# A change to a kernel

A Trainium2 kernel in raw Bass. Each change is traced through the code before it is run; then its result is given, and at the end why.

## The inputs

From the reference program:

~~~python
kernel_name = 'mk_vit_tower_postln_d1_tok_img256_r4_409163'
~~~

The reference program's inputs, by name, type and shape:

~~~text
x: float32 [8, 64, 128, 64]
L0_tok_W: float32 [64, 1152]
L0_ffn_router_w: float32 [8, 64]
L0_ffn_w1: float32 [8, 64, 64]
L0_ffn_b1: float32 [8, 64]
L0_ffn_w2: float32 [8, 64, 64]
L0_ffn_b2: float32 [8, 64]
~~~

## The kernel

This version passes the check below.

~~~python
import math
from contextlib import ExitStack
import numpy as np
import concourse.bass as bass
from concourse import mybir
F32 = mybir.dt.float32
F16 = mybir.dt.float16
BF16 = mybir.dt.bfloat16
ALU = mybir.AluOpType
ACT = mybir.ActivationFunctionType
AX = mybir.AxisListType
B, C, T, V = 8, 64, 128, 64
PATCH, STRIDE = 16, 8
NP = (T + STRIDE - PATCH) // STRIDE + 1
NM = T // STRIDE
NF = 2 * (PATCH // 2 + 1)
D = 64
E = 8
HALF = STRIDE // 2
BP = B // 2
NT = BP * NP
NTOK = 128 * NT
QC = 1024
NQ = NTOK // QC
PAIRS = NT // 2
START = (3, 8, 13)
EARLY = len(START)
LATE_SPLITS = {2: 5, 6: 6, 10: 7}
NS = NQ * NT
NC = NQ * PAIRS
SLOT_BANK = (0, 2, 6)
def slot_of(s):
    q = s // NT
    return (s - NT) % 3 if 0 < q < NQ - 1 else s % 2
def slot_before(s):
    for r in range(s - 1, -1, -1):
        if slot_of(r) == slot_of(s):
            return r
    return -1
NPAIR = E // 2
G = 8
NG = NT // G
CH = 4
NCH = G // CH
WIDE = NPAIR * 128 + E + D
XR = 3
XLEN = NM * HALF * V
CONSTS = 128 + HALF * NF + E + D + 2 * G
def constants():
    c = np.zeros((128, CONSTS + NPAIR * 128), np.float32)
    c[:, 0:128] = np.eye(128)
    for half in range(2):
        for s in range(HALF):
            for f in range(PATCH // 2 + 1):
                a = 2 * math.pi * f * (HALF * half + s) / PATCH
                c[64 * half:64 * half + 64, 128 + NF * s + f] = math.cos(a) / math.sqrt(PATCH)
                c[64 * half:64 * half + 64, 128 + NF * s + NF // 2 + f] = -math.sin(a) / math.sqrt(PATCH)
    at = 128 + HALF * NF
    c[:, at:at + E] = np.arange(E) - E
    at += E
    for row in range(128):
        c[row, at + row % 64] = 1.0
    at += D
    c[:, at:at + G] = -0.5
    c[:, at + G:at + 2 * G] = math.e
    for e in range(E):
        for part in range(2):
            c[part * E + e, CONSTS + 64 * e:CONSTS + 64 * e + 64] = 1.0
    return c
def tower(nc, x, W, router_w, w1, b1, w2, b2, consts, out):
    ctx = ExitStack()
    with ctx:
        def sb(name, shape, dt):
            return ctx.enter_context(nc.sbuf_tensor(name, shape, dt))
        def sem(name):
            return ctx.enter_context(nc.semaphore(name))
        cst = sb("cst", [128, CONSTS], F32)
        ident = cst[:, 0:128]
        dft = cst[:, 128:128 + HALF * NF].rearrange("p (s g) -> p s g", s=HALF)
        at = 128 + HALF * NF
        enum = cst[:, at:at + E]
        at += E
        both = cst[:, at:at + D]
        minus_half = cst[:, at + D:at + D + G]
        euler = cst[:, at + D + G:at + D + 2 * G]
        ident16 = sb("ident16", [128, 128], F16)
        sel = sb("sel", [2 * E, NPAIR * 128], F16)
        weff = sb("weff", [128, HALF, 128], F32)
        xedge = sb("xedge", [128, B, V], F32)
        ring = sb("ring", [128, XR * XLEN], F32)
        xring = ring[:, :].rearrange("p (r m s v) -> p r m s v", r=XR, m=NM, s=HALF)
        probs = ring[:, 0:4 * QC].rearrange("p (i q) -> p i q", i=4)
        probs_lo = ring[:, 4 * QC:6 * QC].bitcast(F16).rearrange("p (i q) -> p i q", i=4)
        sums = sb("sums", [128, B * (NM + 1) * V], F32)
        prod = sums[:, :].rearrange("p (b m c v) -> p b m c v", b=BP, m=NM + 1, c=2)
        outT = sums[:, 0:NTOK]
        wres = sums[:, (NQ - 1) * QC:(NQ - 1) * QC + 2 * WIDE].rearrange("p (i k) -> p i k", i=2)
        big = sb("big", [128, NTOK], F32)
        hilo, lohi = (big[:, i * NTOK // 2:(i + 1) * NTOK // 2].bitcast(F16) for i in range(2))
        h = sb("h", [128, NT, D], F32)
        f = sb("f", [128, NT, D], F32)
        wraw = f[0:D, 0:2 * NF, :].rearrange("o (g h) c -> o g h c", h=2)
        wdft = [h[:, NF * s:NF * s + NF, :] for s in range(3)] + [f[:, 2 * NF:3 * NF, :]]
        wpar = f[:, 3 * NF:3 * NF + 2 * HALF, :].rearrange("p (i s) o -> p i s o", i=2)
        fs = sb("fs", [128, NT, 2 * D], F16)
        sel_f = fs[0:2 * E, 0:2 * NPAIR * 128 // (2 * D), :].rearrange("p j o -> p (j o)").bitcast(F32)
        squares = sb("squares", [128, 2, G, D], F32)
        wpad = sb("wpad", [128, 128], F32)
        stat = sb("stat", [128, 8, NT], F32)
        rowsum = sb("rowsum", [128, NQ * NT], F32)
        rtmp = sb("rtmp", [128, 12, G * E], F32)
        rsmall = sb("rsmall", [128, 8, G], F32)
        wall = sb("wall", [128, WIDE], F32)
        wp = sb("wp", [128, 3, WIDE], BF16)
        w2s = sb("w2s", [128, NPAIR, D], F32)
        b1s = sb("b1s", [128, NPAIR], F32)
        hT = hilo
        combT = sb("combT", [2 * E, 2, G * 128], F16)
        late = ring[:, 0:15 * 512].rearrange("p (i t) -> p i t", t=512)
        hid, hidc, yT = late[:, 0:4], late[:, 4:8], late[:, 8:10]
        sq_o = late[:, 13, :].rearrange("p (j o) -> p j o", o=D)
        att, sq_g, sq_h = wall[:, 0:G * D].rearrange("p (j o) -> p j o", o=D), squares[:, 0], squares[:, 1]
        combine = late[:, 14, :].bitcast(F16)[:, 0:2 * G * 2 * E].rearrange("p (i j e) -> p i j e", i=2, e=2 * E)
        ps = ctx.enter_context(nc.psum_tensor("ps", [128, 4096], F32))
        def bank(i, n=1):
            return ps[:, 512 * i:512 * (i + n)]
        s_cst, s_self, s_wg, s_xe, s_w, s_w1r = (sem(n) for n in ("s_cst", "s_self", "s_wg", "s_xe", "s_w", "s_w1r"))
        s_xb = [sem(f"s_x{i}") for i in range(XR)]
        s_id16, s_zero, s_split, s_wp = (sem(n) for n in ("s_id16", "s_zero", "s_split", "s_wp"))
        s_wfold, s_weff, s_fold, s_sqf, s_wpad = (sem(n) for n in ("s_wfold", "s_weff", "s_fold", "s_sqf", "s_wpad"))
        s_prod, s_prodev, s_tr, s_h, s_pad, s_padev = (sem(n) for n in ("s_prod", "s_prodev", "s_tr", "s_h", "s_pad", "s_padev"))
        s_ss, s_rt, s_fs, s_ftr, s_ftev, s_ftev2 = (sem(n) for n in ("s_ss", "s_rt", "s_fs", "s_ftr", "s_ftev", "s_ftev2"))
        s_sc, s_pr, s_lo, s_ph, s_pv, s_oev = (sem(n) for n in ("s_sc", "s_pr", "s_lo", "s_ph", "s_pv", "s_oev"))
        (s_at, s_att, s_g, s_gsq, s_ss1, s_rn, s_gn, s_res, s_mean, s_cen, s_hsq, s_var, s_rstd, s_ln, s_hhi, s_hs,
         s_htr, s_htev, s_lg, s_gap, s_route, s_centred, s_exp, s_comb, s_ctr, s_cev, s_up, s_gelu, s_ex, s_hc, s_dn, s_yev, s_y, s_z,
         s_mean2, s_cen2, s_osq, s_var2, s_rstd2, s_fin, s_out) = (sem(n) for n in (
             "s_at", "s_att", "s_g", "s_gsq", "s_ss1", "s_rn", "s_gn", "s_res", "s_mean", "s_cen", "s_hsq", "s_var",
             "s_rstd", "s_ln", "s_hhi", "s_hs", "s_htr", "s_htev", "s_lg", "s_gap", "s_route", "s_centred", "s_exp", "s_comb", "s_ctr",
             "s_cev", "s_up", "s_gelu", "s_ex", "s_hc", "s_dn", "s_yev", "s_y", "s_z", "s_mean2", "s_cen2", "s_osq",
             "s_var2", "s_rstd2", "s_fin", "s_out"))
        s_ch = [sem(f"s_ch{i}") for i in range(2)]
        block = ctx.enter_context(nc.Block())
        def chained(eng, s, base=0):
            n = [0]
            def then(ins):
                n[0] += 1
                ins.then_inc(s, 1)
                eng.wait_ge(s, base + n[0])
            return then
        x_h = x.rearrange("b c (m h s) v -> b h c m (s v)", m=NM, h=2)
        out_t = out.rearrange("(bp b2) (v n) o -> bp b2 v n o", b2=2, n=NP)
        @block.sync
        def _(sp):
            for half in range(2):
                sp.dma_start(wraw[:, :, half, :], W.rearrange("o (g c) -> o g c", c=C)).then_inc(s_wg, 16)
            for b in range(B):
                for half in range(2):
                    if b >= XR:
                        sp.wait_ge(s_prod, b - XR + 1)
                    sp.dma_start(xring[64 * half:64 * half + 64, b % XR, :, :, :].rearrange("p m s v -> p m (s v)"),
                                 x_h[b, half]).then_inc(s_xb[b % XR], 16)
            for g in range(NG):
                sp.wait_ge(s_fin, g + 1)
                n0 = g * G % NP
                for b2 in range(2):
                    sp.dma_start(out_t[g * G // NP, b2, :, n0:n0 + G, :],
                                 h[64 * b2:64 * b2 + 64, g * G:(g + 1) * G, :]).then_inc(s_out, 16)
            sp.wait_ge(s_out, 16 * 2 * NG)
        @block.gpsimd
        def _(pool):
            pool.memset(wall[:, :], 0.0).then_inc(s_zero, 1)
            pool.wait_ge(s_zero, 1)
            for half in range(2):
                rows = slice(64 * half, 64 * half + 64)
                pool.dma_start(xedge[rows], x[:, :, T - 1, :].rearrange("b c v -> c b v")).then_inc(s_xe, 16)
                pool.dma_start(wall[rows, 0:512].rearrange("p (e k) -> p e k", e=E),
                               w1.rearrange("e d k -> d e k")).then_inc(s_w, 16)
                with nc.allow_non_contiguous_dma(reason="512 floats"):
                    pool.dma_start(wall[rows, 512:512 + E], router_w.rearrange("e d -> d e")).then_inc(s_w, 16)
                pool.dma_start(wall[half * E:half * E + E, 512 + E:], b2).then_inc(s_w, 16)
                pool.dma_start(w2s[rows], w2[half:E:2].rearrange("i k o -> k i o")).then_inc(s_w1r, 16)
                with nc.allow_non_contiguous_dma(reason="512 floats"):
                    pool.dma_start(b1s[rows], b1[half:E:2].rearrange("i k -> k i")).then_inc(s_w1r, 16)
            pool.wait_ge(s_cst, 16)
            nc.gpsimd.tensor_copy(ident16[:, :], ident).then_inc(s_id16, 1)
            pool.wait_ge(s_self, 16)
            nc.gpsimd.tensor_copy(sel[:, :], sel_f).then_inc(s_id16, 1)
            gt = nc.gpsimd.tensor_tensor
            def sl(n):
                return slice(n * G, n * G + G)
            for i in range(NG):
                pool.wait_ge(s_ss, i + 1)
                gt(stat[:, 2, sl(i)], stat[:, 1, sl(i)], minus_half, ALU.pow).then_inc(s_rt, 1)
            pool.wait_ge(s_w, 96)
            then = chained(pool, s_split)
            then(nc.gpsimd.tensor_copy(wp[:, 0, :], wall[:, :]))
            then(gt(wres[:, 0, :], wall[:, :], wp[:, 0, :], ALU.subtract))
            then(nc.gpsimd.tensor_copy(wp[:, 1, :], wres[:, 0, :]))
            then(gt(wres[:, 1, :], wres[:, 0, :], wp[:, 1, :], ALU.subtract))
            nc.gpsimd.tensor_copy(wp[:, 2, :], wres[:, 1, :]).then_inc(s_wp, 1)
            def wide(v):
                return v.unsqueeze(2).to_broadcast([128, G, D])
            def rsqrt(dst, src, n):
                return gt(stat[:, dst, sl(n)], stat[:, src, sl(n)], minus_half, ALU.pow)
            def exponential(q):
                pool.wait_ge(s_gap, q + 1)
                gt(rsmall[:, 3, :], euler, rsmall[:, 2, :], ALU.pow).then_inc(s_exp, 1)
            def centre(y):
                pool.wait_ge(s_mean, y + 1)
                gt(h[:, sl(y), :], h[:, sl(y), :], wide(stat[:, 2, sl(y)]), ALU.subtract).then_inc(s_cen, 1)
            def attention_scale(x):
                pool.wait_ge(s_ss1, x + 1)
                rsqrt(1, 0, x).then_inc(s_rn, 1)
            def residual(x):
                pool.wait_ge(s_gn, x + 1)
                gt(h[:, sl(x), :], h[:, sl(x), :], f[:, sl(x), :], ALU.add).then_inc(s_res, 1)
            def deviation(y):
                pool.wait_ge(s_var, y + 1)
                rsqrt(7, 3, y).then_inc(s_rstd, 1)
            def low_half(y):
                pool.wait_ge(s_hhi, y + 1)
                gt(fs[:, sl(y), D:2 * D], h[:, sl(y), :], fs[:, sl(y), 0:D], ALU.subtract).then_inc(s_hs, 1)
            for t in range(PAIRS):
                for i in range(EARLY):
                    at = t - START[i]
                    if at == 4:
                        attention_scale(i)
                        pool.wait_ge(s_rn, i + 1)
                        gt(f[:, sl(i), :], f[:, sl(i), :], wide(stat[:, 1, sl(i)]), ALU.mult).then_inc(s_gn, 1)
                        residual(i)
                    if at == 6 and i < EARLY - 1:
                        centre(i)
                    if at == 9 and i < EARLY - 1:
                        deviation(i)
                        pool.wait_ge(s_rstd, i + 1)
                        gt(h[:, sl(i), :], h[:, sl(i), :], wide(stat[:, 7, sl(i)]), ALU.mult).then_inc(s_ln, 1)
                    if at == 12 and i < EARLY - 1:
                        low_half(i)
                    if at == 19 and i == 0:
                        exponential(0)
            def elementwise(x, y, q, z):
                if y < NG:
                    centre(y)
                if z >= 1:
                    pool.wait_ge(s_var2, z)
                    rsqrt(7, 3, z - 1).then_inc(s_rstd2, 1)
                if x < NG:
                    attention_scale(x)
                if y < NG:
                    deviation(y)
                if q < NG:
                    exponential(q)
                if y < NG:
                    low_half(y)
                if x < NG:
                    residual(x)
                if z >= 1:
                    pool.wait_ge(s_rstd2, z)
                    gt(h[:, sl(z - 1), :], h[:, sl(z - 1), :], wide(stat[:, 7, sl(z - 1)]), ALU.mult).then_inc(s_fin, 1)
                if 0 <= z < NG:
                    pool.wait_ge(s_mean2, z + 1)
                    gt(h[:, sl(z), :], h[:, sl(z), :], wide(stat[:, 2, sl(z)]), ALU.subtract).then_inc(s_cen2, 1)
            for g in range(0, NG + 2):
                elementwise(g + 3, g + 2, g + 1, g - 1)
        @block.tensor
        def _(pe):
            mm = nc.tensor.matmul
            pe.wait_ge(s_cst, 16)
            pe.wait_ge(s_wg, 32)
            for g in range(NF):
                last = mm(ps[:, D * g:D * g + D], wraw[:, g, :, :].rearrange("o h c -> o (h c)"), ident[0:D, 0:D],
                          is_transpose=True, start=True, stop=True)
            last.then_inc(s_wfold, 1)
            pe.wait_ge(s_weff, 1)
            def products(b):
                pe.wait_ge(s_xb[b % XR], 32 * (b // XR + 1))
                if b >= 2:
                    pe.wait_ge(s_prodev, b - 1)
                for q in range(2):
                    for s in range(HALF):
                        last = mm(bank(2 * (b % 2) + q).rearrange("p (m v) -> p m v", v=V), weff[:, s, :],
                                  xring[:, b % XR, 8 * q:8 * q + 8, s, :], start=(s == 0), stop=(s == HALF - 1))
                last.then_inc(s_prod, 1)
            def tokens(i):
                bp, n0 = i // 2, 8 * (i % 2)
                pe.wait_ge(s_prodev, 2 * bp + 2)
                pe.wait_ge(s_padev, 1)
                if i >= 1:
                    pe.wait_ge(s_h, i)
                for k in range(8):
                    for s in range(2):
                        last = mm(bank(4 + s)[:, 64 * k:64 * k + 64],
                                  prod[64 * s:64 * s + 64, bp, n0 + k + s, :, :].rearrange("p c v -> p (c v)"),
                                  ident[64 * s:64 * s + 64, 64 * s:64 * s + 64], is_transpose=True, start=True, stop=True)
                last.then_inc(s_tr, 1)
            def split_transposes(i):
                pe.wait_ge(s_fs, i + 1)
                if i >= 1:
                    pe.wait_ge(s_ftev2, i)
                for k in range(8):
                    last = mm(bank(6).bitcast(F16)[:, 128 * k:128 * k + 128], fs[:, 8 * i + k, :], ident16[:, :],
                              is_transpose=True, start=True, stop=True)
                last.then_inc(s_ftr, 1)
                if i >= 1:
                    pe.wait_ge(s_ftev, i)
                for k in range(8):
                    for rows in (0, 64):
                        last = mm(bank(7).bitcast(F16)[rows:rows + 64, 128 * k:128 * k + 128],
                                  fs[:, 8 * i + k, 64 - rows:128 - rows], ident16[:, :], is_transpose=True,
                                  start=True, stop=True)
                last.then_inc(s_ftr, 1)
            for b in range(B):
                products(b)
                if b == 1:
                    pe.wait_ge(s_xe, 32)
                    pe.wait_ge(s_wpad, 1)
                    mm(bank(7).rearrange("p (b v) -> p b v", v=V), wpad[:, :], xedge[:, :, :],
                       start=True, stop=True).then_inc(s_pad, 1)
                if b >= 2:
                    tokens(b - 2)
                if b >= 4:
                    if b == 4:
                        pe.wait_ge(s_id16, 2)
                    split_transposes(b - 4)
            tokens(B - 2)
            split_transposes(4)
            tokens(B - 1)
            pe.wait_ge(s_prodev, B)
            def cross_scores(s):
                k, q0 = s % NT, s // NT * QC
                if slot_before(s) >= 0:
                    pe.wait_ge(s_pr, slot_before(s) + 1)
                for half in range(2):
                    mm(bank(SLOT_BANK[slot_of(s)] + half), hilo[:, 128 * k:128 * k + 128],
                       lohi[:, q0 + 512 * half:q0 + 512 * half + 512], start=True, stop=False, skip_group_check=True)
            def high_scores(s):
                k, q0 = s % NT, s // NT * QC
                for half, of in enumerate((hilo, lohi)):
                    rows = slice(64 * half, 64 * half + 64)
                    last = mm(bank(SLOT_BANK[slot_of(s)] + half), of[rows, 128 * k:128 * k + 128],
                              of[rows, q0 + 512 * half:q0 + 512 * half + 512], start=False, stop=True,
                              skip_group_check=True)
                last.then_inc(s_sc, 1)
            def weighted_high(c):
                pe.wait_ge(s_pr, 2 * c + 2)
                if c % PAIRS == 0 and c > 0:
                    pe.wait_ge(s_oev, c // PAIRS)
                for s in (2 * c, 2 * c + 1):
                    for half in range(2):
                        last = mm(bank(4 + half), fs[:, s % NT, :],
                                  probs[:, s % 4, :].bitcast(BF16)[:, 1024 * half + 1:1024 * half + 1024:2],
                                  start=(s % NT == 0), stop=False, skip_group_check=True)
                last.then_inc(s_ph, 1)
            def weighted_low(c):
                pe.wait_ge(s_lo, 2 * c + 2)
                for half in range(2):
                    for e in range(2):
                        s = 2 * c + e
                        last = mm(bank(4 + half)[64 * e:64 * e + 64, :], fs[:, s % NT, 0:64],
                                  probs_lo[:, s % 4, 512 * half:512 * half + 512],
                                  start=False, stop=(s % NT >= NT - 2), skip_group_check=True)
                last.then_inc(s_pv, 1)
            def attention_tokens(x, k0=0, k1=G):
                if x >= 1 and k0 == 0:
                    pe.wait_ge(s_att, x)
                for k in range(k0, k1):
                    last = mm(bank(6)[:, D * k:D * k + D], outT[:, 128 * (G * x + k):128 * (G * x + k) + 128], both,
                              start=True, stop=True)
                if k1 == G:
                    last.then_inc(s_at, 1)
            def token_transposes(y):
                pe.wait_ge(s_hs, y + 1)
                if y >= 1:
                    pe.wait_ge(s_centred, y)
                if y >= 2:
                    pe.wait_ge(s_cev, y - 1)
                for k in range(G):
                    last = mm(bank(7).bitcast(F16)[:, 128 * k:128 * k + 128], fs[:, G * y + k, :], ident16[:, :],
                              is_transpose=True, start=True, stop=True)
                last.then_inc(s_htr, 1)
            def router_logits(y):
                pe.wait_ge(s_wp, 1)
                pe.wait_ge(s_htev, y + 1)
                if y >= 1:
                    pe.wait_ge(s_cev, y)
                for k in range(G):
                    for part in range(3):
                        last = mm(bank(7)[:, E * k:E * k + E], hT[:, 128 * (G * y + k):128 * (G * y + k) + 128],
                                  wp[:, part, 512:512 + E], start=(part == 0), stop=(part == 2))
                last.then_inc(s_lg, 1)
            def combine_transposes(y):
                pe.wait_ge(s_comb, y + 1)
                pe.wait_ge(s_htev, min(y + 2, NG))
                for k in range(G):
                    last = mm(bank(7).bitcast(F16)[0:2 * E, 128 * k:128 * k + 128], combine[:, y % 2, k, :],
                              ident16[:, :], is_transpose=True, start=True, stop=True)
                last.then_inc(s_ctr, 1)
            def up(u):
                n, i = u // NPAIR, u % NPAIR
                if u >= 2:
                    pe.wait_ge(s_gelu, u - 1)
                for part in range(3):
                    last = mm(bank(u % 2), wp[:, part, 128 * i:128 * i + 128], hT[:, 512 * n:512 * n + 512],
                              start=(part == 0), stop=(part == 2))
                last.then_inc(s_up, 1)
            def beside(t):
                for i in range(EARLY):
                    at = t - START[i]
                    if at == -1:
                        attention_tokens(i)
                    if at == 12 and i == EARLY - 1:
                        attention_tokens(i + 1)
                    if at == 15 and i < EARLY - 1:
                        token_transposes(i)
                    if at == 17 and i == 0:
                        router_logits(i)
                    if at == 25 and i == 0:
                        combine_transposes(i)
                if t == PAIRS - 1:
                    pe.wait_ge(s_pr, NQ * NT - 1)
                    up(0)
                    up(1)
            for c in range(NC + 2):
                q, t = c // PAIRS, c % PAIRS
                boundary = c >= 2 and c < NC and t == 1
                if q == NQ - 1 and t >= 1 or c == NC:
                    if c == NC - PAIRS + 1:
                        pe.wait_ge(s_pr, NS - NT)
                    beside(c - 1 - (NQ - 1) * PAIRS)
                if 1 <= c < PAIRS and t - 1 in LATE_SPLITS:
                    split_transposes(LATE_SPLITS[t - 1])
                if c == 1:
                    pe.wait_ge(s_h, NG)
                if c < PAIRS and t % 4 == 0:
                    pe.wait_ge(s_ftev, t // 4 + 1)
                    pe.wait_ge(s_ftev2, t // 4 + 1)
                if boundary:
                    weighted_low(c - 2)
                if c < NC:
                    for s in (2 * c, 2 * c + 1):
                        cross_scores(s)
                    for s in (2 * c, 2 * c + 1):
                        high_scores(s)
                if c >= 2 and not boundary:
                    weighted_low(c - 2)
                if 1 <= c <= NC:
                    weighted_high(c - 1)
            pe.wait_ge(s_w1r, 64)
            def expand(u):
                n, i = u // NPAIR, u % NPAIR
                pe.wait_ge(s_cev, n // NCH + 1)
                if u >= 2:
                    pe.wait_ge(s_hc, u - 1)
                t0 = 512 * (n % NCH)
                mm(bank(2 + u % 2), sel[:, 128 * i:128 * i + 128], combT[:, n // NCH % 2, t0:t0 + 512],
                   start=True, stop=True).then_inc(s_ex, 1)
            def down(u):
                n, i = u // NPAIR, u % NPAIR
                if u == 0:
                    pe.wait_ge(s_oev, NQ)
                if i == 0 and n >= 1:
                    pe.wait_ge(s_yev, n)
                pe.wait_ge(s_hc, u + 2)
                for e in range(2):
                    last = mm(bank(4)[64 * e:64 * e + 64, :], w2s[:, i + e, :], hidc[:, (u + e) % 4, :],
                              start=(i == 0), stop=False, skip_group_check=True)
                if i == 2:
                    t0 = 512 * (n % NCH)
                    for part in range(3):
                        e = part % 2
                        last = mm(bank(4)[64 * e:64 * e + 64, :], wp[0:2 * E, part, 512 + E:],
                                  combT[:, n // NCH % 2, t0:t0 + 512], start=False, stop=(part > 0),
                                  skip_group_check=True)
                last.then_inc(s_dn, 1)
            def result(n):
                pe.wait_ge(s_yev, n + 1)
                if n >= 1:
                    pe.wait_ge(s_z, n)
                for k in range(CH):
                    last = mm(bank(5)[:, 128 * k:128 * k + 128], yT[:, n % 2, 128 * k:128 * k + 128], ident,
                              is_transpose=True, start=True, stop=True)
                last.then_inc(s_y, 1)
            for g in range(NG + 1):
                for s in range(8):
                    u = 8 * g + s
                    if 2 <= u < 8 * NG:
                        up(u)
                    if 1 <= u <= 8 * NG:
                        expand(u - 1)
                    if u >= 4 and u % 2 == 0 and u - 4 < 8 * NG:
                        down(u - 4)
                    if u >= 7 and u % 4 == 3 and (u - 7) // 4 < 2 * NG:
                        result((u - 7) // 4)
                    if s >= 4 and g + 4 < NG:
                        attention_tokens(g + 4, 2 * s - 8, 2 * s - 6)
                    if s == 7 and 0 <= g + 2 < NG:
                        token_transposes(g + 2)
                    if s == 0 and 1 <= g < NG:
                        combine_transposes(g)
                    if s == 1 and g + 1 < NG:
                        router_logits(g + 1)
        @block.scalar
        def _(act):
            a = nc.scalar.activation
            act.dma_start(cst[:, :], consts[:, 0:CONSTS]).then_inc(s_cst, 16)
            act.dma_start(sel_f, consts[0:2 * E, CONSTS:]).then_inc(s_self, 16)
            def h_squares(i):
                act.wait_ge(s_h, i + 1)
                if i >= 2:
                    act.wait_ge(s_ss, i - 1)
                a(squares[:, i % 2], h[:, G * i:G * i + G, :], ACT.Square).then_inc(s_sqf, 1)
            def split_out(i):
                act.wait_ge(s_ftr, 2 * i + 2)
                a(lohi[:, 1024 * i:1024 * i + 1024], bank(7).bitcast(F16), ACT.Copy).then_inc(s_ftev, 1)
            for b in range(B):
                act.wait_ge(s_prod, b + 1)
                a(prod[:, b // 2, 0:NM, b % 2, :], bank(2 * (b % 2), 2).rearrange("p (m v) -> p m v", v=V),
                  ACT.Copy).then_inc(s_prodev, 1)
                if b == 1:
                    act.wait_ge(s_pad, 1)
                    a(prod[:, :, NM, :, :], bank(7).rearrange("p (b c v) -> p b c v", c=2, v=V),
                      ACT.Copy).then_inc(s_padev, 1)
                if b >= 2:
                    h_squares(b - 2)
                if b >= 4:
                    split_out(b - 4)
            h_squares(B - 2)
            split_out(4)
            h_squares(B - 1)
            def sl(n):
                return slice(n * G, n * G + G)
            def attended_squared(x):
                act.wait_ge(s_g, x + 1)
                a(sq_g, f[:, sl(x), :], ACT.Square).then_inc(s_gsq, 1)
            def centred_squared(y):
                act.wait_ge(s_cen, y + 1)
                a(sq_h, h[:, sl(y), :], ACT.Square).then_inc(s_hsq, 1)
            def high_half(y):
                act.wait_ge(s_ln, y + 1)
                a(fs[:, sl(y), 0:D], h[:, sl(y), :], ACT.Copy).then_inc(s_hhi, 1)
            def transposed_out(y):
                act.wait_ge(s_htr, y + 1)
                a(hT[:, 1024 * y:1024 * y + 1024], bank(7).bitcast(F16), ACT.Copy).then_inc(s_htev, 1)
            def combine_out(g):
                act.wait_ge(s_ctr, g + 1)
                if g >= 2:
                    act.wait_ge(s_y, 2 * g - 2)
                a(combT[:, g % 2, :], bank(7).bitcast(F16)[0:2 * E, :], ACT.Copy).then_inc(s_cev, 1)
            def beside(t):
                for i in range(EARLY):
                    at = t - START[i]
                    if at == 25 and i == 0:
                        combine_out(i)
                    if at == 2:
                        attended_squared(i)
                    if at == 8 and i < EARLY - 1:
                        centred_squared(i)
                    if at == 12 and i < EARLY - 1:
                        high_half(i)
                    if at == 15 and i < EARLY - 1:
                        transposed_out(i)
            for s in range(NS):
                q, k = s // NT, s % NT
                if q == 0 and k % 2 == 0 and k // 2 - 1 in LATE_SPLITS:
                    split_out(LATE_SPLITS[k // 2 - 1])
                act.wait_ge(s_sc, s + 1)
                if s >= 4:
                    act.wait_ge(s_ph, s // 2 - 1)
                    act.wait_ge(s_lo, s - 3)
                a(probs[:, s % 4, :], bank(SLOT_BANK[slot_of(s)], 2), ACT.Exp,
                  accum_out=rowsum[:, s:s + 1]).then_inc(s_pr, 1)
                if q == NQ - 1 and k % 2:
                    beside(k // 2)
            act.wait_ge(s_w1r, 64)
            act.wait_ge(s_pv, NQ * PAIRS - 1)
            for g in range(NG + 2):
                for s in range(8):
                    u, x, y, z = 8 * g + s, g + 3, g + 2, g - 1
                    if u < 8 * NG:
                        act.wait_ge(s_up, u + 1)
                        if u >= 4:
                            act.wait_ge(s_hc, u - 3)
                        a(hid[:, u % 4, :], bank(u % 2), ACT.Gelu, bias=b1s[:, u % 4:u % 4 + 1]).then_inc(s_gelu, 1)
                    if s == 0 and 1 <= g < NG:
                        combine_out(g)
                    if u >= 6 and u % 4 == 2 and (u - 6) // 4 < 2 * NG:
                        n = (u - 6) // 4
                        act.wait_ge(s_dn, 2 * n + 2)
                        if n >= 2:
                            act.wait_ge(s_y, n - 1)
                        a(yT[:, n % 2, :], bank(4), ACT.Copy).then_inc(s_yev, 1)
                    if s == 1 and x < NG:
                        attended_squared(x)
                    if s == 1 and y < NG:
                        centred_squared(y)
                    if s == 5 and y < NG:
                        high_half(y)
                    if s == 7 and y < NG:
                        transposed_out(y)
                    if s == 0 and 0 <= z - 1 < NG:
                        act.wait_ge(s_cen2, z)
                        a(sq_o, h[:, sl(z - 1), :], ACT.Square).then_inc(s_osq, 1)
        @block.vector
        def _(dve):
            tt, ts, cp, red = nc.vector.tensor_tensor, nc.vector.tensor_scalar, nc.vector.tensor_copy, nc.vector.tensor_reduce
            stt = nc.vector.scalar_tensor_tensor
            def wide(v, n, d=D):
                return v.unsqueeze(2).to_broadcast([128, n, d])
            dve.wait_ge(s_wfold, 1)
            raw = ps[:, 0:NF * D].rearrange("p (g o) -> p g o", o=D)
            for s in range(HALF):
                tt(wdft[s], raw, wide(dft[:, s, :], NF), ALU.mult).then_inc(s_fold, 1)
            for s in range(HALF):
                dve.wait_ge(s_fold, s + 1)
                by_f = wdft[s].rearrange("p (r f) o -> p o r f", r=2)
                for odd in range(2):
                    last = red(wpar[:, odd, s, :], by_f[:, :, :, odd::2], AX.XY, ALU.add)
            last.then_inc(s_fold, 1)
            dve.wait_ge(s_fold, HALF + 1)
            tt(weff[:, :, 0:D], wpar[:, 0], wpar[:, 1], ALU.add)
            tt(weff[:, :, D:2 * D], wpar[:, 0], wpar[:, 1], ALU.subtract).then_inc(s_weff, 1)
            dve.wait_ge(s_weff, 1)
            red(wpad[:, :], weff[:, :, :].rearrange("p s k -> p k s"), AX.X, ALU.add).then_inc(s_wpad, 1)
            then = chained(dve, s_ch[0])
            def tokens_out(i):
                dve.wait_ge(s_tr, i + 1)
                red(h[:, 8 * i:8 * i + 8, :], bank(4, 2).rearrange("p (s n o) -> p n o s", s=2, o=D),
                    AX.X, ALU.add).then_inc(s_h, 1)
            def norms(i):
                sl = slice(G * i, G * i + G)
                dve.wait_ge(s_sqf, i + 1)
                then(red(stat[:, 0, sl], squares[:, i % 2], AX.X, ALU.add))
                ts(stat[:, 1, sl], stat[:, 0, sl], 1e-24, None, ALU.max).then_inc(s_ss, 1)
            def normed(i):
                sl = slice(G * i, G * i + G)
                dve.wait_ge(s_rt, i + 1)
                then(tt(f[:, sl, :], h[:, sl, :], wide(stat[:, 2, sl], G), ALU.mult))
                then(cp(fs[:, sl, 0:D], f[:, sl, :]))
                tt(fs[:, sl, D:2 * D], f[:, sl, :], fs[:, sl, 0:D], ALU.subtract).then_inc(s_fs, 1)
            def splits_out(i):
                dve.wait_ge(s_ftr, 2 * i + 1)
                cp(hilo[:, 1024 * i:1024 * i + 1024], bank(6).bitcast(F16)).then_inc(s_ftev2, 1)
            for b in range(2, B):
                tokens_out(b - 2)
                if b >= 4:
                    splits_out(b - 4)
                norms(b - 2)
                normed(b - 2)
            tokens_out(B - 2)
            splits_out(4)
            norms(B - 2)
            tokens_out(B - 1)
            normed(B - 2)
            norms(B - 1)
            normed(B - 1)
            def low_part(s):
                dve.wait_ge(s_pr, s + 1)
                if s >= 4:
                    dve.wait_ge(s_pv, s // 2 - 1)
                tt(probs_lo[:, s % 4, :], probs[:, s % 4, :], probs[:, s % 4, :].bitcast(BF16)[:, 1:2 * QC:2],
                   ALU.subtract).then_inc(s_lo, 1)
            def sums_out(q):
                dve.wait_ge(s_pv, (q + 1) * PAIRS)
                cp(outT[:, q * QC:q * QC + QC], bank(4, 2)).then_inc(s_oev, 1)
            then = chained(dve, s_ch[1])
            def shares(n0, n1):
                t = slice(n0 * G, n1 * G)
                then(red(stat[:, 4, t], rowsum[:, :].rearrange("p (q k) -> p k q", q=NQ)[:, t, :], AX.X, ALU.add))
                then(nc.vector.reciprocal(stat[:, 5, t], stat[:, 4, t]))
                then(ts(stat[:, 6, t], stat[:, 5, t], 1.0 - 0.8, None, ALU.mult))
            def sl(n):
                return slice(n * G, n * G + G)
            def attended(x):
                dve.wait_ge(s_at, x + 1)
                tt(att, bank(6).rearrange("p (j o) -> p j o", o=D), wide(stat[:, 6, sl(x)], G),
                   ALU.mult).then_inc(s_att, 1)
                dve.wait_ge(s_att, x + 1)
                stt(f[:, sl(x), :], f[:, sl(x), :], 0.8, att, ALU.mult, ALU.add).then_inc(s_g, 1)
            def attended_squares(x):
                dve.wait_ge(s_gsq, x + 1)
                then(red(stat[:, 5, sl(x)], sq_g, AX.X, ALU.add))
                ts(stat[:, 0, sl(x)], stat[:, 5, sl(x)], 1e-24, None, ALU.max).then_inc(s_ss1, 1)
            def attended_normed(x):
                dve.wait_ge(s_rn, x + 1)
                tt(f[:, sl(x), :], f[:, sl(x), :], wide(stat[:, 1, sl(x)], G), ALU.mult).then_inc(s_gn, 1)
            def mean(n, ready, done):
                dve.wait_ge(*ready)
                then(red(stat[:, 5, sl(n)], h[:, sl(n), :], AX.X, ALU.add))
                ts(stat[:, 2, sl(n)], stat[:, 5, sl(n)], 1.0 / D, None, ALU.mult).then_inc(done, 1)
            def variance(n, squares, ready, done):
                dve.wait_ge(*ready)
                then(red(stat[:, 5, sl(n)], squares, AX.X, ALU.add))
                ts(stat[:, 3, sl(n)], stat[:, 5, sl(n)], 1.0 / D, 1e-5, ALU.mult, ALU.add).then_inc(done, 1)
            def scaled(n, ready, done):
                dve.wait_ge(*ready)
                tt(h[:, sl(n), :], h[:, sl(n), :], wide(stat[:, 7, sl(n)], G), ALU.mult).then_inc(done, 1)
            def by_tile(v):
                return v.rearrange("p (t e) -> p t e", e=E)
            def R(i):
                return by_tile(rtmp[:, i, :])
            def of_tile(i):
                return wide(rsmall[:, i, :], G, E)
            numbers = enum.unsqueeze(1).to_broadcast([128, G, E])
            STEPS = 14
            ORDER = (0, 1, 2, 3, 4, 5, 6, 8, 7, 9, 10, 11, 12, 13)
            NEEDS = {1: 0, 2: 1, 3: 2, 4: 3, 5: 4, 6: 5, 7: 6, 9: 8, 10: 7, 11: 10, 12: 11, 13: 12, 14: 13}
            def logits_out(y):
                dve.wait_ge(s_lg, y + 1)
                logits = by_tile(bank(7)[:, 0:G * E])
                then(red(rsmall[:, 0, :], logits, AX.X, ALU.max))
                tt(R(0), logits, of_tile(0), ALU.subtract).then_inc(s_centred, 1)
            def route(y, step):
                if step in NEEDS:
                    dve.wait_ge(s_route, STEPS * y + ORDER.index(NEEDS[step]) + 1)
                else:
                    dve.wait_ge(s_centred, y + 1)
                if step == 0:
                    stt(R(2), R(0), 0.0, numbers, ALU.is_equal, ALU.mult).then_inc(s_route, 1)
                if step == 1:
                    red(rsmall[:, 1, :], R(2), AX.X, ALU.min).then_inc(s_route, 1)
                if step == 2:
                    tt(R(3), numbers, of_tile(1), ALU.is_equal).then_inc(s_route, 1)
                if step == 3:
                    stt(R(4), R(3), -1e30, R(0), ALU.mult, ALU.add).then_inc(s_route, 1)
                if step == 4:
                    red(rsmall[:, 2, :], R(4), AX.X, ALU.max).then_inc(s_gap, 1)
                    dve.wait_ge(s_gap, y + 1)
                    tt(R(5), R(4), of_tile(2), ALU.is_equal).then_inc(s_route, 1)
                if step == 5:
                    tt(R(6), R(5), numbers, ALU.mult).then_inc(s_route, 1)
                if step == 6:
                    red(rsmall[:, 4, :], R(6), AX.X, ALU.min).then_inc(s_route, 1)
                if step == 7:
                    tt(R(7), numbers, of_tile(4), ALU.is_equal).then_inc(s_route, 1)
                if step == 8:
                    dve.wait_ge(s_exp, y + 1)
                    ts(rsmall[:, 5, :], rsmall[:, 3, :], 1.0, None, ALU.add).then_inc(s_route, 1)
                if step == 9:
                    nc.vector.reciprocal(rsmall[:, 6, :], rsmall[:, 5, :]).then_inc(s_route, 1)
                if step == 10:
                    tt(R(8), R(7), of_tile(3), ALU.mult).then_inc(s_route, 1)
                if step == 11:
                    tt(R(9), R(8), R(3), ALU.add).then_inc(s_route, 1)
                if step == 12:
                    tt(R(10), R(9), of_tile(6), ALU.mult).then_inc(s_route, 1)
                if step == 13:
                    if y >= 2:
                        dve.wait_ge(s_ctr, y - 1)
                    cp(combine[:, y % 2, :, 0:E], R(10)).then_inc(s_route, 1)
                if step == 14:
                    tt(combine[:, y % 2, :, E:2 * E], R(10), combine[:, y % 2, :, 0:E], ALU.subtract).then_inc(s_comb, 1)
            def weigh(u):
                dve.wait_ge(s_gelu, u + 1)
                dve.wait_ge(s_ex, u + 1)
                if u >= 4:
                    dve.wait_ge(s_dn, u // 2 - 1)
                tt(hidc[:, u % 4, :], hid[:, u % 4, :], bank(2 + u % 2), ALU.mult).then_inc(s_hc, 1)
            def residual(n):
                dve.wait_ge(s_y, n + 1)
                t = slice(CH * n, CH * n + CH)
                y = bank(5).rearrange("p (j s o) -> p j s o", s=2, o=D)
                then(stt(h[:, t, :], h[:, t, :], 2.0, y[:, :, 0, :], ALU.mult, ALU.add))
                tt(h[:, t, :], h[:, t, :], y[:, :, 1, :], ALU.add).then_inc(s_z, 1)
            STEPS_OF = {1: ((), (), (0,)), 2: ((), (1,), (2,)), 3: ((), (3,), ()), 4: ((), (4,), (5,)),
                        5: ((), (6,), (8, 7)), 6: ((9, 10), (11,), ()), 7: ((), (12,), (13,))}
            def beside(t):
                for i in range(EARLY):
                    at = t - START[i]
                    if at == 0:
                        shares(i, i + 1)
                        attended(i)
                    if at == 13 and i == EARLY - 1:
                        shares(EARLY, EARLY + 1)
                        attended(EARLY)
                    if at == 3:
                        attended_squares(i)
                    if at == 6:
                        mean(i, (s_res, i + 1), s_mean)
                    if at == 9 and i < EARLY - 1:
                        variance(i, sq_h, (s_hsq, i + 1), s_var)
                    if at >= 17 and i == 0:
                        if at == 17:
                            logits_out(i)
                        for step in (ORDER + (STEPS,))[max(0, 3 * (at - 18)):max(0, 3 * (at - 18) + 3)]:
                            route(i, step)
            for s in range(NS):
                q, k = s // NT, s % NT
                if q == 0 and k % 2 == 0 and k // 2 - 1 in LATE_SPLITS:
                    splits_out(LATE_SPLITS[k // 2 - 1])
                if s == NS - NT:
                    dve.wait_ge(s_wp, 1)
                if q > 0 and k == 0:
                    sums_out(q - 1)
                low_part(s)
                if q == NQ - 1 and k % 2:
                    beside(k // 2)
            sums_out(NQ - 1)
            for g in range(NG + 3):
                for s in range(8):
                    u, x, y, q, z = 8 * g + s, g + 3, g + 2, g + 1, g - 1
                    steps = STEPS_OF.get(s, ((),) * 3) if 0 <= q < NG else ((),) * 3
                    for step in steps[0]:
                        route(q, step)
                    if 1 <= u <= 8 * NG:
                        weigh(u - 1)
                    if s == 1 and 0 <= q < NG:
                        logits_out(q)
                    if s == 0 and 1 <= g < NG:
                        route(g, STEPS)
                    for step in steps[1]:
                        route(q, step)
                    if u >= 8 and u % 4 == 0 and (u - 8) // 4 < 2 * NG:
                        residual((u - 8) // 4)
                    if s == 0 and EARLY < x < NG:
                        attended(x)
                    if s == 3 and x == EARLY:
                        shares(EARLY + 1, NG)
                    if s == 0 and 1 <= z <= NG:
                        variance(z - 1, sq_o, (s_osq, z), s_var2)
                    if s == 2 and x < NG:
                        attended_squares(x)
                    if s == 2 and 0 <= y < NG:
                        variance(y, sq_h, (s_hsq, y + 1), s_var)
                    if s == 4 and x < NG:
                        attended_normed(x)
                    if s == 4 and 0 <= y < NG:
                        scaled(y, (s_rstd, y + 1), s_ln)
                    if s == 7 and x < NG:
                        mean(x, (s_res, x + 1), s_mean)
                    if s == 5 and 0 <= z < NG:
                        mean(z, (s_z, 2 * z + 2), s_mean2)
                    for step in steps[2]:
                        route(q, step)
_INS = ["x", "L0_tok_W", "L0_ffn_router_w", "L0_ffn_w1", "L0_ffn_b1", "L0_ffn_w2", "L0_ffn_b2"]
def kernel(**inputs):
    import numpy as _np
    import concourse.bacc as _bacc
    from concourse import mybir as _mybir
    from concourse.bass_utils import run_bass_kernel_spmd as _run
    nc = _bacc.Bacc("TRN2", target_bir_lowering=False, num_devices=1)
    arrays, args = {}, []
    for name in _INS:
        a = _np.ascontiguousarray(inputs[name])
        arrays[f"in_{name}_dram"] = a
        args.append(nc.dram_tensor(f"in_{name}_dram", a.shape, _mybir.dt.from_np(a.dtype), kind="ExternalInput").ap())
    c = constants()
    arrays["consts_dram"] = c
    args.append(nc.dram_tensor("consts_dram", c.shape, _mybir.dt.from_np(c.dtype), kind="ExternalInput").ap())
    args.append(nc.dram_tensor("out_dram", (B, V * NP, D), _mybir.dt.float32, kind="ExternalOutput").ap())
    tower(nc, *args)
    r = _run(nc, [arrays], core_ids=[0])
    return r.results[0]["out_dram"]
~~~

## The check

Each version is built for the chip and then run in the instruction-level simulator with its race detector on. The run must end, and the outputs must be finite and agree with the reference within bounds. A version can fail by a data race, a semaphore race, a deadlock, NaN or inf, wrong values, a read of memory that it has not written, or a refusal by the build. The simulator fills memory that was never written with NaN and refuses most reads of bytes that still belong to an earlier tile. The race detector takes semaphore waits and drains, with what follows from them, as order. Queue order serves between TensorE's matmuls and transposes, except in the row-tile case below; on another engine it does not order a compute instruction's write after an earlier compute instruction's read, whatever the distance. It also counts as data races, when nothing orders them, two engines on one PSUM bank and 32-partition quadrant, reads included; two matmuls from different row tiles of one tiling mode into one bank and quadrant; and two Pool instructions in which different Q7 cores both read or both write the same 16 partitions, the cores being counted from each operand's start partition. A wait on an engine's compute instruction covers its earlier compute instructions. Most reads of SBUF or PSUM bytes last written under another tensor's name are refused, padding included.

## Change 1, to the kernel above

~~~diff
--- before.py
+++ after.py
@@ -90,7 +90,7 @@
         ring = sb("ring", [128, XR * XLEN], F32)
         xring = ring[:, :].rearrange("p (r m s v) -> p r m s v", r=XR, m=NM, s=HALF)
         probs = ring[:, 0:4 * QC].rearrange("p (i q) -> p i q", i=4)
-        probs_lo = ring[:, 4 * QC:6 * QC].bitcast(F16).rearrange("p (i q) -> p i q", i=4)
+        probs_lo = ring[:, 4 * QC:8 * QC].bitcast(F16).rearrange("p (i q) -> p i q", i=8)
         sums = sb("sums", [128, B * (NM + 1) * V], F32)
         prod = sums[:, :].rearrange("p (b m c v) -> p b m c v", b=BP, m=NM + 1, c=2)
         outT = sums[:, 0:NTOK]
@@ -120,7 +120,7 @@
         hid, hidc, yT = late[:, 0:4], late[:, 4:8], late[:, 8:10]
         sq_o = late[:, 13, :].rearrange("p (j o) -> p j o", o=D)
         att, sq_g, sq_h = wall[:, 0:G * D].rearrange("p (j o) -> p j o", o=D), squares[:, 0], squares[:, 1]
-        combine = late[:, 14, :].bitcast(F16)[:, 0:2 * G * 2 * E].rearrange("p (i j e) -> p i j e", i=2, e=2 * E)
+        combine = ring[:, 8 * QC:8 * QC + 512].bitcast(F16)[:, 0:2 * G * 2 * E].rearrange("p (i j e) -> p i j e", i=2, e=2 * E)
         ps = ctx.enter_context(nc.psum_tensor("ps", [128, 4096], F32))
         def bank(i, n=1):
             return ps[:, 512 * i:512 * (i + n)]
@@ -130,7 +130,7 @@
         s_wfold, s_weff, s_fold, s_sqf, s_wpad = (sem(n) for n in ("s_wfold", "s_weff", "s_fold", "s_sqf", "s_wpad"))
         s_prod, s_prodev, s_tr, s_h, s_pad, s_padev = (sem(n) for n in ("s_prod", "s_prodev", "s_tr", "s_h", "s_pad", "s_padev"))
         s_ss, s_rt, s_fs, s_ftr, s_ftev, s_ftev2 = (sem(n) for n in ("s_ss", "s_rt", "s_fs", "s_ftr", "s_ftev", "s_ftev2"))
-        s_sc, s_pr, s_lo, s_ph, s_pv, s_oev = (sem(n) for n in ("s_sc", "s_pr", "s_lo", "s_ph", "s_pv", "s_oev"))
+        s_sc, s_pr, s_lo, s_ph, s_px, s_pv, s_oev = (sem(n) for n in ("s_sc", "s_pr", "s_lo", "s_ph", "s_px", "s_pv", "s_oev"))
         (s_at, s_att, s_g, s_gsq, s_ss1, s_rn, s_gn, s_res, s_mean, s_cen, s_hsq, s_var, s_rstd, s_ln, s_hhi, s_hs,
          s_htr, s_htev, s_lg, s_gap, s_route, s_centred, s_exp, s_comb, s_ctr, s_cev, s_up, s_gelu, s_ex, s_hc, s_dn, s_yev, s_y, s_z,
          s_mean2, s_cen2, s_osq, s_var2, s_rstd2, s_fin, s_out) = (sem(n) for n in (
@@ -335,12 +335,30 @@
                        lohi[:, q0 + 512 * half:q0 + 512 * half + 512], start=True, stop=False, skip_group_check=True)
             def high_scores(s):
                 k, q0 = s % NT, s // NT * QC
-                for half, of in enumerate((hilo, lohi)):
-                    rows = slice(64 * half, 64 * half + 64)
-                    last = mm(bank(SLOT_BANK[slot_of(s)] + half), of[rows, 128 * k:128 * k + 128],
-                              of[rows, q0 + 512 * half:q0 + 512 * half + 512], start=False, stop=True,
-                              skip_group_check=True)
+                for m in (0, 64):
+                    for half, of in enumerate((hilo, lohi)):
+                        rows = slice(64 * half, 64 * half + 64)
+                        last = mm(bank(SLOT_BANK[slot_of(s)] + half)[m:m + 64, :],
+                                  of[rows, 128 * k + m:128 * k + m + 64],
+                                  of[rows, q0 + 512 * half:q0 + 512 * half + 512], start=False, stop=True,
+                                  skip_group_check=True)
                 last.then_inc(s_sc, 1)
+            def weighted_low_rows(c, swapped):
+                if swapped:
+                    pe.wait_ge(s_px, c // 2 - c // PAIRS + 1)
+                else:
+                    pe.wait_ge(s_lo, 2 * c + 2)
+                    if c >= 2:
+                        pe.wait_ge(s_pv, c // 2)
+                for e in range(2):
+                    s = 2 * c + e
+                    for r in range(2):
+                        rows, half = slice(64 * r, 64 * r + 64), 1 - r if swapped else r
+                        last = mm(bank(4 + half)[64 * e:64 * e + 64, :], fs[rows, s % NT, 0:64],
+                                  probs_lo[rows, s % 8, 512 * half:512 * half + 512],
+                                  start=False, stop=(s % NT >= NT - 2), skip_group_check=True)
+                if c % 2 == 1:
+                    last.then_inc(s_pv if swapped else s_px, 1)
             def weighted_high(c):
                 pe.wait_ge(s_pr, 2 * c + 2)
                 if c % PAIRS == 0 and c > 0:
@@ -357,9 +375,10 @@
                     for e in range(2):
                         s = 2 * c + e
                         last = mm(bank(4 + half)[64 * e:64 * e + 64, :], fs[:, s % NT, 0:64],
-                                  probs_lo[:, s % 4, 512 * half:512 * half + 512],
+                                  probs_lo[:, s % 8, 512 * half:512 * half + 512],
                                   start=False, stop=(s % NT >= NT - 2), skip_group_check=True)
-                last.then_inc(s_pv, 1)
+                if c % 2 == 1:
+                    last.then_inc(s_pv, 1)
             def attention_tokens(x, k0=0, k1=G):
                 if x >= 1 and k0 == 0:
                     pe.wait_ge(s_att, x)
@@ -422,7 +441,9 @@
                     up(1)
             for c in range(NC + 2):
                 q, t = c // PAIRS, c % PAIRS
-                boundary = c >= 2 and c < NC and t == 1
+                boundary = c >= 2 and t == 1
+                rows_of = (c - 3) // 2 if c % 2 else (c - 4) // 2
+                low_rows = rows_of >= 0 and 2 * rows_of % PAIRS != PAIRS - 2
                 if q == NQ - 1 and t >= 1 or c == NC:
                     if c == NC - PAIRS + 1:
                         pe.wait_ge(s_pr, NS - NT)
@@ -435,14 +456,16 @@
                     pe.wait_ge(s_ftev, t // 4 + 1)
                     pe.wait_ge(s_ftev2, t // 4 + 1)
                 if boundary:
+                    weighted_low(c - 3)
                     weighted_low(c - 2)
                 if c < NC:
                     for s in (2 * c, 2 * c + 1):
                         cross_scores(s)
-                    for s in (2 * c, 2 * c + 1):
-                        high_scores(s)
-                if c >= 2 and not boundary:
-                    weighted_low(c - 2)
+                for e in range(2):
+                    if c < NC:
+                        high_scores(2 * c + e)
+                    if low_rows:
+                        weighted_low_rows(2 * rows_of + e, c % 2 == 0)
                 if 1 <= c <= NC:
                     weighted_high(c - 1)
             pe.wait_ge(s_w1r, 64)
@@ -572,7 +595,8 @@
                 if q == NQ - 1 and k % 2:
                     beside(k // 2)
             act.wait_ge(s_w1r, 64)
-            act.wait_ge(s_pv, NQ * PAIRS - 1)
+            act.wait_ge(s_ph, NC - 1)
+            act.wait_ge(s_lo, NS - 2)
             for g in range(NG + 2):
                 for s in range(8):
                     u, x, y, z = 8 * g + s, g + 3, g + 2, g - 1
@@ -655,12 +679,12 @@
             normed(B - 1)
             def low_part(s):
                 dve.wait_ge(s_pr, s + 1)
-                if s >= 4:
-                    dve.wait_ge(s_pv, s // 2 - 1)
-                tt(probs_lo[:, s % 4, :], probs[:, s % 4, :], probs[:, s % 4, :].bitcast(BF16)[:, 1:2 * QC:2],
+                if s >= 8:
+                    dve.wait_ge(s_pv, (s // 2 - 4) // 2 + 1)
+                tt(probs_lo[:, s % 8, :], probs[:, s % 4, :], probs[:, s % 4, :].bitcast(BF16)[:, 1:2 * QC:2],
                    ALU.subtract).then_inc(s_lo, 1)
             def sums_out(q):
-                dve.wait_ge(s_pv, (q + 1) * PAIRS)
+                dve.wait_ge(s_pv, (q + 1) * PAIRS // 2)
                 cp(outT[:, q * QC:q * QC + QC], bank(4, 2)).then_inc(s_oev, 1)
             then = chained(dve, s_ch[1])
             def shares(n0, n1):
~~~

### Trace

**1. The hunks, in order.** Sizes: NP=16, NM=16, NT=64, QC=1024, NQ=8, PAIRS=32, NS=512, NC=256, XLEN=4096, so `ring` is 12288 floats.
- `probs_lo`: ring floats 4096..8191, 8 slots of 512 floats instead of 4.
- `combine`: moves from floats 7168.. to 8192...
- New semaphore `s_px`.
- `high_scores`: four K=64, M=64 matmuls instead of two with M=128.
- New `weighted_low_rows`: row halves into banks 4 and 5, counting `s_px` or `s_pv`.
- `weighted_low`: `s % 8`, increment only for odd c.
- PE loop: `boundary` includes c=257, with new `rows_of` and `low_rows`.
- ACT tail: `s_ph` 255 and `s_lo` 510 instead of `s_pv` 255.
- DVE: new `s_pv` counts in `low_part` and `sums_out`.

**2. Memory overlays.** Bitcasting 4096 floats gives 8192 f16 = 8×1024, so the shape fits. Slot i starts at float 4096+512i. `combine` uses 128 floats from 8192, outside `probs_lo` and `late` (0..7679). That place held x slot 2, last read by `products(5)`. DVE writes it in the last chunk of queries, long after it waited `s_pr`, which follows `s_sc`, which PE issued after every product. Slots 4..7 lie in x slot 1, last read by `products(7)`, and the same chain orders them. All bytes stay under the name "ring". `yT` lies on slots 0 and 1, and `sq_o` (6656) now lies on slot 5. Is either written too early? `yT` waits `s_dn`, and `down(0)` waits `s_oev` 8, which follows every low product. `sq_o` waits `s_cen2`, which follows `s_z` and `s_y`, later still. Closed.

**3. `high_scores`.** Half 0 uses rows 0:64 into an even bank (0, 2, 6) and half 1 uses rows 64:128 into an odd bank, for both m. Each bank sees one row tile; only the column tile changes, and the Trainium skill allows different column tiles into one bank. `of[rows, 128*k+m : +64]` gives output partitions m..m+63, so the product is unchanged. The K=128 `cross_scores` set the bits with start=True, and all four quadrants receive a stop. `s_sc` is on the last matmul, which covers the others.

**4. Which chunks get their low product, and once only?** Odd c: rows_of=(c-3)//2, chunks c-3 and c-2, unswapped. Even c: rows_of=(c-4)//2, chunks c-4 and c-3, swapped.
- c=0,1,2: rows_of=-2,-1,-1, nothing.
- c=3: chunks 0,1 unswapped; c=4: 0,1 swapped; c=5: 2,3 unswapped.
- c=31: 28,29 unswapped; c=32: swapped.
- c=33: rows_of=15, 30%32=30, excluded; the boundary runs `weighted_low(30)` and `(31)`. c=34: excluded.
- c=35: 32,33 unswapped; c=36: swapped.
- c=255: 252,253 unswapped; c=256: swapped; c=257: t=1, `weighted_low(254)` and `(255)`.

Unswapped adds row half 0 to bank 4 and row half 1 to bank 5; swapped adds the other two. Together they make the full K=128 sum for both banks. Complete, with no repeat.

**5. Row tiles in banks 4 and 5.** Unswapped has row 0→bank 4 and row 64→bank 5; swapped is the reverse, so the two phases need order.
- Swapped pair p waits `s_px` ≥ c//2 - c//32 + 1. Pair 0: 1. Pair 14: 15. Pair 16 (c=32): 16-1+1=16; increments so far are pairs 0..14 and 16 = 16. Pair 126 (c=252): 126-7+1=120; 127 pairs less 7 excluded = 120. Exact.
- Unswapped pair p waits `s_pv` ≥ p. Pair 1 waits 1, given by chunk 1 swapped at c=4. Pair 16 waits 16: fifteen swapped plus `weighted_low(31)`.

The increment sits on the last matmul of both chunks. The Trainium skill says matmuls complete in program order, across tiles too, so the earlier row-0 matmul is covered. The neighbours `weighted_high` and `weighted_low` are K=128, another tiling mode. Closed.

**6. Start bits and the drain.** `weighted_high(32)` at the end of c=33 has start=True. The swapped pass of 28,29 (c=32) and low 30,31 (start of c=33) precede it, and c=33 and c=34 have no rows work. `sums_out(0)` waits `s_pv` 16 = 32//2, given by chunk 31; `weighted_high(32)` waits `s_oev` 1. No PE write to bank 4 or 5 lies between. Stops come only in `weighted_low(31)`, s%64 = 62 and 63, both partition halves and both banks. The last drain waits 128, given by chunk 255.

**7. Reuse of `probs_lo` slots.** `low_part(s)`, cc=s//2, overwrites chunk cc-4 and waits `s_pv` ≥ (cc-4)//2+1.
- s=8: cc=4, value 1, pair 0 swapped at c=4. Correct, not one early.
- s=63: cc=31, value 14, pair 13, c=30.
- s=68: cc=34, value 16, pair 15, c=33.
- s=511: cc=255, value 126, pair 125, c=254.

The unswapped read waits `s_lo` 2c+2; the swapped read follows it on PE. Closed.

**8. Deadlock?** At odd c PE needs `low_part(2c-3)`, cc=c-2, odd, whose `s_pv` comes from iteration c-3; its exp needs scores of c-2. `weighted_high(c-1)` needs exp(2c-1), which needs `s_lo` ≥ 2c-4, that is `low_part(2c-5)`, cc=c-3, whose release comes at iteration c-3 or earlier. The two-slot wait of `cross_scores(2c+1)` is `s_pr` ≥ 2c, the same condition. For even cc the release comes in iteration cc itself, while PE first needs that result at cc+3. At c=33, `s_lo` 64 needs only iteration 30's `s_pv`; DVE reaches `sums_out(0)` after `low_part(63)` and PE releases it before its own `s_oev` wait. `beside` on PE at c=225+t needs DVE work at t' ≤ t, hence releases up to iteration 224+t', already issued. The final `s_pr` 511 needs `low_part(506)`, value 125, from c=252. No cycle.

**9. ACT tail.** `hid` covers `probs` slots 0 and 1, s=508,509. `s_ph` 255 covers `weighted_high(254)`, which reads both; `s_lo` 510 covers DVE's reads and, through `s_pr`, ACT's own writes. `hidc` covers slots 2 and 3 and is written by DVE after `sums_out(7)`, whose `s_pv` 128 follows `weighted_high(255)` and `s_lo` 512.

**10. Later reads of `fs`.** The swapped pass delays reads of `fs`. `high_half(0)` rewrites tiles 0..7 after exp of cc=239, which waited `s_ph` 238, PE iteration 238. The last low read of tiles 0..7 is chunk 227, swapped at c=230. Tiles 8..15: chunk 231 at c=234, against `s_ph` 243. `high_half(2)` follows `s_ph` 255. Closed.

**11. Legality.** K=64 at partitions 0 or 64 and output at 0 or 64 fit the rule that starts are 0/32/64/96. Both operands are f16, N=512 is one bank. One semaphore more stays below the 256 on the core, of which some are reserved.

**12. Weighing.** No fault was found. The riskiest new access is the swapped row-64 matmul into bank 4 after the unswapped row-0 one; `pe.wait_ge(s_px, c // 2 - c // PAIRS + 1)` closes it, and `pe.wait_ge(s_pv, c // 2)` closes the way back. The forecast is a pass, with the remaining doubt on how row tiles are matched across modes.

Verdict before the run: it passes the check (chance of passing: 88 in 100).

### Result

The version passed the check. It also gave the right result on a Trainium2 chip.

## Why change 1 passed

A near version failed with a data race:

~~~text
PsumBankConflict: PSUM bank conflict (core 0): PE WRITE(ps) and the earlier PE WRITE(ps) both use PSUM bank 5, partitions 0-31, and nothing orders them: the earlier instruction is PE instruction #417 and engine PE is only synchronized with PE instructions through #415. PSUM collision: two Tensor Engine matmuls from different row tiles (stationary operands at SBUF partitions 64 and 0, tiling mode 64x64) write the same PSUM bank quadrant (partitions 0-63 and 0-63) without ordering. The PE array runs different row tiles of one tiling mode concurrently; on trn2 this is NRT error 1004 (PSUM_COLLISION) at 4 or more fp32 columns per matmul and silently wrong sums at 1-2 columns.
[cut]
~~~

From that version to this one:

~~~diff
--- before.py
+++ after.py
@@ -131,5 +131,5 @@
         s_prod, s_prodev, s_tr, s_h, s_pad, s_padev = (sem(n) for n in ("s_prod", "s_prodev", "s_tr", "s_h", "s_pad", "s_padev"))
         s_ss, s_rt, s_fs, s_ftr, s_ftev, s_ftev2 = (sem(n) for n in ("s_ss", "s_rt", "s_fs", "s_ftr", "s_ftev", "s_ftev2"))
-        s_sc, s_pr, s_lo, s_ph, s_pv, s_oev = (sem(n) for n in ("s_sc", "s_pr", "s_lo", "s_ph", "s_pv", "s_oev"))
+        s_sc, s_pr, s_lo, s_ph, s_px, s_pv, s_oev = (sem(n) for n in ("s_sc", "s_pr", "s_lo", "s_ph", "s_px", "s_pv", "s_oev"))
         (s_at, s_att, s_g, s_gsq, s_ss1, s_rn, s_gn, s_res, s_mean, s_cen, s_hsq, s_var, s_rstd, s_ln, s_hhi, s_hs,
          s_htr, s_htev, s_lg, s_gap, s_route, s_centred, s_exp, s_comb, s_ctr, s_cev, s_up, s_gelu, s_ex, s_hc, s_dn, s_yev, s_y, s_z,
@@ -345,6 +345,10 @@
                 last.then_inc(s_sc, 1)
             def weighted_low_rows(c, swapped):
-                if not swapped:
+                if swapped:
+                    pe.wait_ge(s_px, c // 2 - c // PAIRS + 1)
+                else:
                     pe.wait_ge(s_lo, 2 * c + 2)
+                    if c >= 2:
+                        pe.wait_ge(s_pv, c // 2)
                 for e in range(2):
                     s = 2 * c + e
@@ -354,6 +358,6 @@
                                   probs_lo[rows, s % 8, 512 * half:512 * half + 512],
                                   start=False, stop=(s % NT >= NT - 2), skip_group_check=True)
-                if swapped and c % 2 == 1:
-                    last.then_inc(s_pv, 1)
+                if c % 2 == 1:
+                    last.then_inc(s_pv if swapped else s_px, 1)
             def weighted_high(c):
                 pe.wait_ge(s_pr, 2 * c + 2)
~~~

The easiest place to break is the change of row tile in banks 4 and 5. The unswapped pass writes rows 64:128 into bank 5, and the swapped pass then writes rows 0:64 into the same bank and quadrants. Queue order does not serve between row tiles of one tiling mode: the check and the message state this, and the PSUM page leaves that synchronisation to software.

`pe.wait_ge(s_px, c // 2 - c // PAIRS + 1)` orders swapped after unswapped. `pe.wait_ge(s_pv, c // 2)` orders the next unswapped pair after the swapped one.

The near version lacked both waits and had no `s_px`. Its message names bank 5, stationary partitions 64 and 0, mode 64x64. Counting matmuls and transposes only, #415 is the last `high_scores(7)` matmul, which carries `s_sc`, and #417 is the first row-64 matmul of chunk 1 (s=2) into bank 5. The other party is likely the first swapped row-0 matmul at c=4.

The counts are exact. Swapped pair 16 waits 16, with 15 earlier increments plus its own unswapped one. Unswapped pair 16 waits `s_pv` 16, which `weighted_low(31)` completes. `high_scores` needs no such wait, since each of its banks gets one row half only.

The trace in hindsight. The forecast was right. Step 5 decided it, with steps 6 and 7 for the drain and slot reuse.

Step 8 is false in "For even cc the release comes in iteration cc itself": for cc=34 the release is `weighted_low(31)` in iteration 33, as step 7 says. Likewise "whose s_pv comes from iteration c-3" fails at c=37: cc=35 is released in iteration 33, not 34. Both releases are earlier, so the deadlock argument stands.

The run settles step 12's doubt: the K=128 matmuls between the passes raised no conflict in the simulator, and the chip gave the right result.

To carry over. When a K=128 matmul is split into row halves whose target banks are swapped between passes, check that each bank's change of row tile has a semaphore wait or an explicit drain in both directions, and count any such waits across the chunks that skip the split.
